# A change to a kernel

A Trainium2 kernel in raw Bass. Each change is traced through the code before it is run; then its result is given, and at the end why.

## The inputs

The reference program's inputs, by name, type and shape:

~~~text
r_dense_features: float32 [512, 128]
ids: int32 [512, 26]
tbl_0: float32 [1250, 128]
tbl_1: float32 [1000, 128]
tbl_2: float32 [1250, 128]
tbl_3: float32 [1250, 128]
tbl_4: float32 [12500, 128]
tbl_5: float32 [1250, 128]
tbl_6: float32 [125000, 128]
tbl_7: float32 [1000, 128]
tbl_8: float32 [12500, 128]
tbl_9: float32 [1250, 128]
tbl_10: float32 [1250, 128]
tbl_11: float32 [1250, 128]
tbl_12: float32 [12500, 128]
tbl_13: float32 [1000, 128]
tbl_14: float32 [12500, 128]
tbl_15: float32 [12500, 128]
tbl_16: float32 [1000, 128]
tbl_17: float32 [12500, 128]
tbl_18: float32 [1250, 128]
tbl_19: float32 [1000, 128]
tbl_20: float32 [1250, 128]
tbl_21: float32 [1000, 128]
tbl_22: float32 [12500, 128]
tbl_23: float32 [1000, 128]
tbl_24: float32 [1250, 128]
tbl_25: float32 [1000, 128]
W_top1: float32 [607, 512]
b_top1: float32 [512]
W_top2: float32 [512, 256]
b_top2: float32 [256]
W_top3: float32 [256, 1]
~~~

## The kernel

This version passes the check below. Lines that stand in the diff are not repeated here, as marked.

~~~python
from contextlib import ExitStack
import numpy as np
import concourse.bass as bass
from concourse import mybir
F32 = mybir.dt.float32
F32R = mybir.dt.float32r
I32 = mybir.dt.int32
ALU = mybir.AluOpType
ACT = mybir.ActivationFunctionType
TABLES = 26
FEATURES = TABLES + 1
# ... lines 12 to 27 stand in the diff
        for g in range(SLOTS):
            for i in range(PAIR_PARTS):
                c = 4 * i + k
                if g >= FEATURES or c >= COLUMNS:
                    yield 32 * k + g, i, None, False
                elif c + 1 <= g <= c + 13:
                    yield 32 * k + g, i, (c, g), False
                elif c + COLUMNS < FEATURES and g != c + COLUMNS:
                    yield 32 * k + g, i, (min(g, c + COLUMNS), max(g, c + COLUMNS)), True
                else:
                    yield 32 * k + g, i, None, False
def pieces():
    whole = [(n * BLOCK, BLOCK) for n in range(7)]
    return whole + [(7 * BLOCK, UNIT), (7 * BLOCK + UNIT, UNIT)]
PIECES = pieces()
def pieces_through(sample):
    return sum(first + count <= sample for first, count in PIECES)
def units_of(turns):
    return [at for at in turns if isinstance(at, int)]
def rests_of(turns):
    return [int(at[1:]) for at in turns if isinstance(at, str)]
def dlrm_program(nc, ids, gathered_tables, hot_ids, hot_tables, dense, w_dense, w_pairs, w2, columns, late_rows, y):
    batch, dim = dense.shape
    P = 128
    tiles, units, blocks = batch // P, batch // UNIT, batch // BLOCK
    tile_blocks, quads = P // BLOCK, BLOCK // 4
    hidden1, hidden2 = w_pairs.shape[2], w2.shape[1]
# ... lines 55 to 63 stand in the diff
        def psum(name, shape):
# ... lines 65 to 74 stand in the diff
        pairs = sbuf("pairs", [P, 2, 2, PAIR_PARTS, P])
        late_sb = sbuf("late_sb", [P, PAIR_PARTS], I32)
        w_pairs_sb = sbuf("w_pairs_sb", [P, PAIR_PARTS, hidden1])
        w_dense_sb = sbuf("w_dense_sb", [P, 2, hidden1])
        w_dense_sum = sbuf("w_dense_sum", [P, hidden1])
        w2_sb = sbuf("w2_sb", [P, n1, hidden2])
        columns_sb = sbuf("columns_sb", [P, n1 + n2 + n2])
        b1_sb, b2_sb, w3_sb = columns_sb[:, 0:n1], columns_sb[:, n1:n1 + n2], columns_sb[:, n1 + n2:n1 + 2 * n2]
        hidden1_t = sbuf("hidden1_t", [P, n1, P])
# ... lines 84 to 94 stand in the diff
        rest_ps = psum("rest_ps", [P, 512])
        gram_ps = psum("gram_ps", [P, 2, quads, SLOTS])
        layer1_ps = psum("layer1_ps", [P, 512])
        layer2_ps = psum("layer2_ps", [P, 2, 512])
        ids_in, dense_in, rows_found = sem("ids_in"), sem("dense_in"), sem("rows_found")
        hot_in = [sem(f"hot_in{n}") for n in range(n_hot)]
        weights_in = sem("weights_in")
        w_dense_summed, start_zeroed = sem("w_dense_summed"), sem("start_zeroed")
        ident_zeroed, ident_made, row_ids_made = sem("ident_zeroed"), sem("ident_made"), sem("row_ids_made")
        hi_made, hi_banked, lo_made, distance_made = sem("hi_made"), sem("hi_banked"), sem("lo_made"), sem("distance_made")
        one_hot_dve, one_hot_act = sem("one_hot_dve"), sem("one_hot_act")
# ... lines 106 to 112 stand in the diff
        gram_done, pairs_act, pairs_dve, folded = sem("gram_done"), sem("pairs_act"), sem("pairs_dve"), sem("folded")
        layer1_done, layer1_out = sem("layer1_done"), sem("layer1_out")
        layer2_done, layer2_out, layer2_out_dve = sem("layer2_done"), sem("layer2_out"), sem("layer2_out_dve")
        layer3_done, y_out, y_stored = sem("layer3_done"), sem("y_out"), sem("y_stored")
        n_weight_loads = 5
        slots = features_t[:, :, :].rearrange("p b s -> p s b")
        first_gathered = 1 + n_hot
        first_rest = first_gathered + TOGETHER * GROUPS
        def ring_at(n):
            return n % RING * BLOCK
        def unit_columns(u):
            at = ring_at(u // 2) + u % 2 * UNIT
            return features_t[:, at:at + UNIT, first_gathered:first_rest]
        def turned_unit(u):
            return turn_ps[:, u % 2, :].rearrange("p (b s) -> p b s", s=TOGETHER * GROUPS)
        def pair_block(n, j, k):
            count = len(range(k, COLUMNS, 4))
            first, size = PIECES[n]
            b, nq = first % P + j, size // 4
            src = gram_ps[32 * j:32 * j + FEATURES, n % 2, 0:nq, 0:2 * COLUMNS].rearrange("p q (h c) -> p q h c", h=2)
            src = src[:, :, :, k:k + 4 * (count - 1) + 1:4].rearrange("p q h i -> p h i q")
# ... lines 134 to 141 stand in the diff
        last_layer1_at = [layer1_ps[:, 0:P], turn_ps[:, 0, 0:P], turn_ps[:, 1, 0:P], rest_ps[:, 0:P]]
        last_layer2_at = [layer2_ps[:, 1, 0:P], gram_ps[:, 0, 0:4, :].rearrange("p q c -> p (q c)")]
        last_layer3_at = gram_ps[0:1, 1, 0:4, :].rearrange("p q c -> p (q c)")
        y_line = y.rearrange("(o b) c -> o (b c)", o=1)
        with nc.Block() as block:
            @block.sync
            def _(sp):
                sp.dma_start(ids_sb[:, :, :], ids).then_inc(ids_in, 16)
# ... lines 150 to 158 stand in the diff
                for t in range(tiles - 2):
                    sp.wait_ge(y_out, t + 1)
                    sp.dma_start(y_line[:, t * P:(t + 1) * P], y_row[0:1, t * P:(t + 1) * P]).then_inc(y_stored, 16)
                sp.wait_ge(y_out, tiles)
                sp.dma_start(y_line[:, (tiles - 2) * P:], y_row[0:1, (tiles - 2) * P:]).then_inc(y_stored, 16)
                sp.wait_ge(y_stored, 16 * (tiles - 1))
# ... lines 165 to 189 stand in the diff
                def place_unit(u):
                    if u // 2 >= RING:
                        act.wait_ge(gram_done, u // 2 - RING + 1)
                    act.wait_ge(turned, u + 1)
                    act.copy(unit_columns(u), turned_unit(u)).then_inc(placed, 1)
                def one_hot_part(i):
                    n, c = hot_list[i]
                    at = act_share.index(i)
# ... lines 198 to 204 stand in the diff
                    nc.scalar.activation(one_hot[:, i % ring, :], distance[:, at % 2, :], ACT.Relu, scale=-1.0,
                                         bias=1.0).then_inc(one_hot_act, 1)
# ... lines 207 to 233 stand in the diff
                        act.wait_ge(dense_turned, 1)
                        nc.scalar.activation(whole_t[:, 0, :], turn_ps[:, 0, :], ACT.Copy).then_inc(dense_copied, 1)
                    if n >= 1:
                        copy_whole(n - 1)
                    if n + 2 < n_hot:
                        high_part(n + 2)
                    for u in units_of(TURN_EARLY.get(n - 1, ())):
                        place_unit(u)
                copy_whole(n_hot - 1)
                act.wait_ge(weights_in, 16 * n_weight_loads)
                def pairs_of_act(n):
                    act.wait_ge(gram_done, n + 1)
                    for j in (0, 1):
                        for k in range(4):
                            last = act.copy(*pair_block(n, j, k))
                    last.then_inc(pairs_act, 1)
                def layer1_relu(t, at):
                    for m in range(n1):
                        if t < tiles - 1:
                            act.wait_ge(layer1_done, (t + 1) * n1)
                        else:
                            act.wait_ge(layer1_done, t * n1 + m + 1)
                        nc.scalar.activation(hidden1_t[:, m, :], at[m], ACT.Relu, bias=b1_sb[:, m:m + 1]).then_inc(layer1_out, 1)
                def layer2_relu(t, at, parts=range(n2)):
                    act.wait_ge(layer2_done, t + 1)
                    for m in parts:
                        nc.scalar.activation(hidden2_t[:, t % 2, m, :], at[m], ACT.Relu, bias=b2_sb[:, m:m + 1]).then_inc(layer2_out, 1)
                def results(t, at):
# ... lines 262 to 268 stand in the diff
                place_unit(7)
                pairs_of_act(3)
                place_unit(8)
                layer1_relu(0, layer1_at)
                place_unit(9)
                pairs_of_act(4)
                layer2_relu(0, layer2_at)
                place_unit(10)
                results(0, layer3_at)
                layer1_relu(1, layer1_at)
                place_unit(11)
                pairs_of_act(5)
                layer2_relu(1, layer2_at)
                results(1, layer3_at)
                place_unit(12)
                place_unit(13)
                pairs_of_act(6)
                layer1_relu(2, layer1_at)
                place_unit(14)
                layer2_relu(2, layer2_at)
                results(2, layer3_at)
                pairs_of_act(7)
                place_unit(15)
                pairs_of_act(8)
                layer1_relu(tiles - 1, last_layer1_at)
                layer2_relu(tiles - 1, last_layer2_at, range(n2 - 1))
                results(tiles - 1, last_layer3_at)
# ... lines 296 to 306 stand in the diff
                        dve.wait_ge(gram_done, n - RING + 1)
                    at = ring_at(n)
                    nc.vector.tensor_copy(slots[:, 0:count, at:at + BLOCK],
                                          whole_t[:, 0:count, n * BLOCK:(n + 1) * BLOCK]).then_inc(whole_placed, 1)
# ... lines 311 to 327 stand in the diff
                        dve.wait_ge(hot_in[n], 32)
# ... lines 329 to 341 stand in the diff
                    place_whole(n)
                dve.wait_ge(weights_in, 16 * n_weight_loads)
                nc.vector.tensor_tensor(w_dense_sum[:, :], w_dense_sb[:, 0, :], w_dense_sb[:, 1, :], ALU.add).then_inc(w_dense_summed, 1)
                dve.wait_ge(whole_made, n_hot)
                def pairs_of_dve(n):
                    dve.wait_ge(gram_done, n + 1)
                    for j in (2, 3):
                        for k in range(4):
                            last = nc.vector.tensor_copy(*pair_block(n, j, k))
                    last.then_inc(pairs_dve, 1)
                def fold(n):
                    dve.wait_ge(pairs_act, n + 1)
                    dve.wait_ge(pairs_dve, n + 1)
                    first, size = PIECES[n]
                    b = first % P
                    both = pairs[:, first // P % 2, :, :, b:b + size]
                    late = late_sb[:, :].rearrange("p (i o) -> p i o", o=1).broadcast_to([P, PAIR_PARTS, size])
# ... lines 359 to 368 stand in the diff
                place_whole(5)
# ... lines 370 to 386 stand in the diff
                fold(8)
                dve.wait_ge(layer2_done, tiles)
                nc.vector.tensor_scalar(hidden2_t[:, (tiles - 1) % 2, n2 - 1, :], last_layer2_at[n2 - 1], b2_sb[:, n2 - 1:n2], 0.0,
                                        ALU.add, ALU.max).then_inc(layer2_out_dve, 1)
            @block.tensor
            def _(pe):
                def turn_unit(u):
                    if u >= 2:
                        pe.wait_ge(placed, u - 1)
                    pe.wait_ge(rows_in[u], 16 * GROUPS)
                    for m in range(GROUPS):
# ... lines 398 to 408 stand in the diff
                            turn_unit(at)
                        else:
                            turn_rest(int(at[1:]))
                def products(n):
                    first, size = PIECES[n]
                    of = first // BLOCK
                    pe.wait_ge(whole_placed, of + 1)
                    pe.wait_ge(last_placed, 1)
                    pe.wait_ge(placed, (first + size) // UNIT)
                    pe.wait_ge(rest_placed, of + 1)
                    if n < 2:
                        pe.wait_ge(whole_made, n_hot - 1 + n)
                    else:
                        pe.wait_ge(pairs_act, n - 1)
                        pe.wait_ge(pairs_dve, n - 1)
                    for q in range(size // 4):
                        for j in range(4):
                            b = ring_at(of) + first % BLOCK + q * 4 + j
                            last = nc.tensor.matmul(gram_ps[32 * j:32 * j + FEATURES, n % 2, q, 0:2 * COLUMNS],
                                                    features_t[:, b, 0:FEATURES],
                                                    features_t[:, b, 0:2 * COLUMNS], start=True, stop=True)
                    last.then_inc(gram_done, 1)
                def layer1_dense(t, m, at):
                    nc.tensor.matmul(at[m], w_dense_sum[:, m * P:(m + 1) * P], whole_t[:, 0, t * P:(t + 1) * P], start=True, stop=False)
                def layer1_pairs(t, m, at):
                    pe.wait_ge(folded, pieces_through((t + 1) * P))
                    for i in range(PAIR_PARTS):
                        last = nc.tensor.matmul(at[m], w_pairs_sb[:, i, m * P:(m + 1) * P], pairs[:, t % 2, 0, i, :],
                                                start=False, stop=(i == PAIR_PARTS - 1))
                    last.then_inc(layer1_done, 1)
                def layer1(t):
                    if t >= 1:
                        pe.wait_ge(layer1_out, t * n1)
                    for m in range(n1):
                        layer1_dense(t, m, layer1_at)
                        layer1_pairs(t, m, layer1_at)
                def layer2(t, at):
                    pe.wait_ge(layer1_out, (t + 1) * n1)
                    if t >= 1:
                        pe.wait_ge(y_out, t)
                    for m in range(n2):
                        for i in range(n1):
                            last = nc.tensor.matmul(at[m], w2_sb[:, i, m * P:(m + 1) * P],
                                                    hidden1_t[:, i, :], start=(i == 0), stop=(i == n1 - 1))
                    last.then_inc(layer2_done, 1)
                def layer3(t, at, of_act=n2):
                    pe.wait_ge(layer2_out, t * n2 + of_act)
                    for i in range(n2):
                        last = nc.tensor.matmul(at, w3_sb[:, i:i + 1], hidden2_t[:, t % 2, i, :], start=(i == 0), stop=(i == n2 - 1))
                    last.then_inc(layer3_done, 1)
# ... lines 459 to 466 stand in the diff
                        pe.wait_ge(one_hot_act, act_share.index(i) + 1)
                    else:
                        pe.wait_ge(one_hot_dve, i + 1 - len([a for a in act_share if a < i]))
# ... lines 470 to 514 stand in the diff
                products(7)
                turn_unit(15)
                products(8)
                pe.wait_ge(layer1_out, (tiles - 1) * n1)
                for m in range(n1):
                    layer1_dense(tiles - 1, m, last_layer1_at)
                for m in range(n1):
                    layer1_pairs(tiles - 1, m, last_layer1_at)
                for i in range(n1):
                    pe.wait_ge(layer1_out, (tiles - 1) * n1 + i + 1)
                    for m in range(n2):
                        last = nc.tensor.matmul(last_layer2_at[m], w2_sb[:, i, m * P:(m + 1) * P],
                                                hidden1_t[:, i, :], start=(i == 0), stop=(i == n1 - 1))
                last.then_inc(layer2_done, 1)
                pe.wait_ge(layer2_out_dve, 1)
                layer3(tiles - 1, last_layer3_at, of_act=n2 - 1)
def kernel(**inputs):
    import numpy as _np
    import concourse.bacc as _bacc
    from concourse import mybir as _mybir
    from concourse.bass_utils import run_bass_kernel_spmd as _run
    nc = _bacc.Bacc("TRN2", target_bir_lowering=False, num_devices=1)
    arrays = {}
    def give(name, a):
        a = _np.ascontiguousarray(a)
        arrays[f"in_{name}"] = a
        return nc.dram_tensor(f"in_{name}", a.shape, _mybir.dt.from_np(a.dtype), kind="ExternalInput").ap()
    w1 = _np.asarray(inputs["W_top1"])
    dim = inputs["r_dense_features"].shape[1]
    pair_row = {}
    for a in range(FEATURES):
        for b in range(a + 1, FEATURES):
            pair_row[a, b] = dim + len(pair_row)
    w_pairs = _np.zeros((128, PAIR_PARTS, w1.shape[1]), w1.dtype)
    late_rows = _np.zeros((128, PAIR_PARTS), _np.int32)
    for p, i, pair, late in pair_places():
        late_rows[p, i] = late
        if pair is not None:
            w_pairs[p, i] = w1[pair_row[tuple(sorted(FEATURE_OF[s] for s in pair))]]
    w_dense = _np.stack([w1[:dim], w1[dim + len(pair_row):]])
    columns = _np.concatenate([_np.asarray(inputs[n]).reshape(-1, 128).T for n in ("b_top1", "b_top2", "W_top3")], axis=1)
# ... lines 556 to 577 stand in the diff
        give("w2", inputs["W_top2"]),
        give("columns", columns),
        give("late_rows", late_rows),
    ]
    y = nc.dram_tensor("y", (inputs["ids"].shape[0], 1), _mybir.dt.float32, kind="ExternalOutput").ap()
    dlrm_program(nc, *args, y)
    r = _run(nc, [arrays], core_ids=[0])
    return r.results[0]["y"]
~~~

## The check

Each version is built for the chip and then run in the instruction-level simulator with its race detector on. The run must end, and the outputs must be finite and agree with the reference within bounds. A version can fail by a data race, a semaphore race, a deadlock, NaN or inf, wrong values, a read of memory that it has not written, or a refusal by the build. The simulator fills memory that was never written with NaN and refuses most reads of bytes that still belong to an earlier tile.

## Change 1, to the kernel above

~~~diff
--- before.py
+++ after.py
@@ -12,16 +12,16 @@
 SLOTS = 32
 COLUMNS = 14
 PAIR_PARTS = 4
-HOT = (1, 7, 13, 16, 19, 21, 23, 25)
-HOT_PARTS = 8
+HOT = (1, 7, 13, 16, 19, 21, 23, 25, 0)
+HOT_PARTS = (8, 8, 8, 8, 8, 8, 8, 8, 10)
 GATHERED = tuple(i for i in range(TABLES) if i not in HOT)
 UNIT, BLOCK = 32, 64
 TOGETHER = 4
 GROUPS = len(GATHERED) // TOGETHER
 REST = len(GATHERED) - TOGETHER * GROUPS
-GATHERS = 2 * GROUPS + 1
+GATHERS = 4 * GROUPS + 1
 RING = 3
-TURN_EARLY = {1: ("r0", 0), 2: (1, "r1"), 3: (2,), 5: (3, "r2"), 6: (4,)}
+TURN_EARLY = {1: ("r0", 0), 2: (1,), 3: (2,), 4: (3, "r1"), 6: (4,), 7: (5,)}
 FEATURE_OF = (0, *(1 + i for i in HOT), *(1 + i for i in GATHERED))
 def pair_places():
     for k in range(4):
@@ -55,9 +55,10 @@
     n1, n2 = hidden1 // P, hidden2 // P
     n_hot = len(HOT)
     ring, table_ring = 8, 4
-    hot_list = [(n, c) for n in range(n_hot) for c in range(HOT_PARTS)]
+    hot_list = [(n, c) for n in range(n_hot) for c in range(HOT_PARTS[n])]
+    max_parts = max(HOT_PARTS)
     act_share = [i for i, (n, c) in enumerate(hot_list) if c == 5]
-    assert GROUPS == 4 and REST * BLOCK == P and hidden1 == 512 and 1 + n_hot + len(GATHERED) == FEATURES
+    assert GROUPS == 4 and REST == 1 and hidden1 == 512 and 1 + n_hot + len(GATHERED) == FEATURES
     with ExitStack() as ctx:
         def sbuf(name, shape, dt=F32):
             return ctx.enter_context(nc.sbuf_tensor(name, shape, dt))
@@ -65,10 +66,10 @@
             return ctx.enter_context(nc.psum_tensor(name, shape, F32))
         def sem(name):
             return ctx.enter_context(nc.semaphore(name))
-        ids_sb = sbuf("ids_sb", [P, blocks + 1, GATHERS], I32)
-        row_at = sbuf("row_at", [P, blocks, GATHERS], I32)
+        ids_sb = sbuf("ids_sb", [P, tiles + 1, GATHERS], I32)
+        row_at = sbuf("row_at", [P, tiles, GATHERS], I32)
         rows = sbuf("rows", [P, units, GROUPS, dim])
-        rest_rows = sbuf("rest_rows", [P, blocks, dim])
+        rest_rows = sbuf("rest_rows", [P, tiles, dim])
         dense_rows = sbuf("dense_rows", [P, tiles, dim])
         whole_t = sbuf("whole_t", [P, 1 + n_hot, batch])
         features_t = sbuf("features_t", [P, RING * BLOCK, SLOTS])
@@ -84,11 +85,11 @@
         hidden2_t = sbuf("hidden2_t", [P, 2, n2, P])
         y_row = sbuf("y_row", [1, batch])
         ident = sbuf("ident", [P, P])
-        row_ids = sbuf("row_ids", [P, HOT_PARTS])
+        row_ids = sbuf("row_ids", [P, 2, max_parts])
         hot_ids_sb = sbuf("hot_ids_sb", [P, n_hot, batch], I32)
-        table_sb = sbuf("table_sb", [P, table_ring, HOT_PARTS * dim])
-        table_hi = sbuf("table_hi", [P, 3, HOT_PARTS * dim], F32R)
-        table_lo = sbuf("table_lo", [P, 3, HOT_PARTS * dim], F32R)
+        table_sb = sbuf("table_sb", [P, table_ring, max_parts * dim])
+        table_hi = sbuf("table_hi", [P, 3, max_parts * dim], F32R)
+        table_lo = sbuf("table_lo", [P, 3, max_parts * dim], F32R)
         distance = sbuf("distance", [P, 2, batch])
         one_hot = sbuf("one_hot", [P, ring, batch], F32R)
         turn_ps = psum("turn_ps", [P, 2, 512])
@@ -106,7 +107,7 @@
         one_hot_used, whole_made = sem("one_hot_used"), sem("whole_made")
         dense_turned, dense_copied = sem("dense_turned"), sem("dense_copied")
         rows_in = [sem(f"rows_in{u}") for u in range(units)]
-        rest_in = [sem(f"rest_in{n}") for n in range(blocks)]
+        rest_in = [sem(f"rest_in{t}") for t in range(tiles)]
         turned, placed = sem("turned"), sem("placed")
         rest_turned, rest_placed = sem("rest_turned"), sem("rest_placed")
         whole_placed, last_placed = sem("whole_placed"), sem("last_placed")
@@ -134,8 +135,17 @@
             return pairs[32 * k:32 * k + FEATURES, first // P % 2, :, 0:count, b:b + 4 * (nq - 1) + 1:4], src
         def hot_bank(n):
             return gram_ps[:, n % 2, :, :].rearrange("p q c -> p (q c)")
-        half_banks = [layer1_ps[:, :], layer2_ps[:, 0, :], layer2_ps[:, 1, :]]
-        half = HOT_PARTS * dim // 2
+        banks = [layer1_ps[:, :], layer2_ps[:, 0, :], layer2_ps[:, 1, :]]
+        banked = [(n, c, min(c + 4, HOT_PARTS[n])) for n in range(n_hot) for c in range(0, HOT_PARTS[n], 4)]
+        def columns_of(c, end):
+            return slice(c * dim, end * dim)
+        def banked_before(n):
+            return len([at for at in banked if at[0] < n])
+        def used_through(n):
+            return sum(HOT_PARTS[:n + 1])
+        def row_id(n, c):
+            kind = sorted(set(HOT_PARTS)).index(HOT_PARTS[n])
+            return row_ids[:, kind, c:c + 1]
         layer1_at = [layer1_ps[:, m * P:(m + 1) * P] for m in range(n1)]
         layer2_at = [layer2_ps[:, 0, m * P:(m + 1) * P] for m in range(n2)]
         layer3_at = layer2_ps[0:1, 0, n2 * P:(n2 + 1) * P]
@@ -150,9 +160,9 @@
                 for n in range(n_hot):
                     sp.dma_start(hot_ids_sb[:, n, :], hot_ids[n:n + 1, :].broadcast_to([P, batch])).then_inc(hot_in[n], 16)
                     if n >= table_ring:
-                        sp.wait_ge(lo_made, 2 * (n - table_ring + 1))
+                        sp.wait_ge(lo_made, banked_before(n - table_ring + 1))
                     if n > 0:
-                        sp.dma_start(table_sb[:, n % table_ring, :], hot_tables[:, n, :]).then_inc(hot_in[n], 16)
+                        sp.dma_start(table_sb[:, n % table_ring, 0:HOT_PARTS[n] * dim], hot_tables[n]).then_inc(hot_in[n], 16)
                 sp.dma_start(w_dense_sb[:, :, :], w_dense.rearrange("c p n -> p c n")).then_inc(weights_in, 16)
                 sp.dma_start(w_pairs_sb[:, :, :], w_pairs).then_inc(weights_in, 16)
                 sp.dma_start(w2_sb[:, :, :], w2.rearrange("(c p) n -> p c n", p=P)).then_inc(weights_in, 16)
@@ -165,25 +175,26 @@
             @block.gpsimd
             def _(pool):
                 nc.gpsimd.memset(ident[:, :], 0.0).then_inc(ident_zeroed, 1)
-                nc.gpsimd.iota(row_ids[:, :], pattern=[[1, HOT_PARTS]], base=0, channel_multiplier=HOT_PARTS,
-                               allow_small_or_imprecise_dtypes=True).then_inc(row_ids_made, 1)
+                for kind, parts in enumerate(sorted(set(HOT_PARTS))):
+                    nc.gpsimd.iota(row_ids[:, kind, 0:parts], pattern=[[1, parts]], base=0, channel_multiplier=parts,
+                                   allow_small_or_imprecise_dtypes=True).then_inc(row_ids_made, 1)
                 pool.wait_ge(ident_zeroed, 1)
                 nc.gpsimd.affine_select(out=ident[:, :], in_=ident[:, :], compare_op=ALU.not_equal, fill=1.0,
                                         base=0, pattern=[[-1, P]], channel_multiplier=1).then_inc(ident_made, 1)
                 pool.wait_ge(rows_found, 1)
-                for n in range(blocks):
-                    pool.indirect_dma_start(rest_rows[:, n, :], None, gathered_tables,
-                                            bass.IndirectOffsetOnAxis(ap=row_at[:, n, GATHERS - 1:GATHERS], axis=0)
-                                            ).then_inc(rest_in[n], 16)
-                    for h in range(2):
+                for t in range(tiles):
+                    pool.indirect_dma_start(rest_rows[:, t, :], None, gathered_tables,
+                                            bass.IndirectOffsetOnAxis(ap=row_at[:, t, GATHERS - 1:GATHERS], axis=0)
+                                            ).then_inc(rest_in[t], 16)
+                    for h in range(4):
                         for m in range(GROUPS):
                             at = h * GROUPS + m
-                            pool.indirect_dma_start(rows[:, 2 * n + h, m, :], None, gathered_tables,
-                                                    bass.IndirectOffsetOnAxis(ap=row_at[:, n, at:at + 1], axis=0)
-                                                    ).then_inc(rows_in[2 * n + h], 16)
+                            pool.indirect_dma_start(rows[:, 4 * t + h, m, :], None, gathered_tables,
+                                                    bass.IndirectOffsetOnAxis(ap=row_at[:, t, at:at + 1], axis=0)
+                                                    ).then_inc(rows_in[4 * t + h], 16)
             @block.scalar
             def _(act):
-                act.dma_start(table_sb[:, 0, :], hot_tables[:, 0, :]).then_inc(hot_in[0], 16)
+                act.dma_start(table_sb[:, 0, 0:HOT_PARTS[0] * dim], hot_tables[0]).then_inc(hot_in[0], 16)
                 act.dma_start(dense_rows[:, :, :], dense.rearrange("(t p) d -> p t d", p=P)).then_inc(dense_in, 16)
                 act.dma_start(columns_sb[:, :], columns).then_inc(weights_in, 16)
                 act.dma_start(late_sb[:, :], late_rows).then_inc(weights_in, 16)
@@ -198,7 +209,7 @@
                     if at >= 2:
                         act.wait_ge(one_hot_act, at - 1)
                     nc.scalar.activation(distance[:, at % 2, :], hot_ids_sb[:, n, :], ACT.Abs, scale=-1.0,
-                                         bias=row_ids[:, c:c + 1]).then_inc(distance_made, 1)
+                                         bias=row_id(n, c)).then_inc(distance_made, 1)
                     if i >= ring:
                         act.wait_ge(one_hot_used, i - ring + 1)
                     act.wait_ge(distance_made, at + 1)
@@ -207,27 +218,31 @@
                 def high_part(n):
                     act.wait_ge(hot_in[n], 32)
                     if n >= 3:
-                        act.wait_ge(one_hot_used, HOT_PARTS * (n - 2))
-                    for h in range(2):
-                        own = slice(h * half, (h + 1) * half)
+                        act.wait_ge(one_hot_used, used_through(n - 3))
+                    made = banked_before(n + 1)
+                    if n > 0:
+                        own = columns_of(0, HOT_PARTS[n])
+                        nc.scalar.activation(table_hi[:, n % 3, own], table_sb[:, n % table_ring, own],
+                                             ACT.Copy).then_inc(hi_made, made - banked_before(n))
+                    for at, (of, c, end) in enumerate(banked):
+                        if of != n:
+                            continue
+                        own = columns_of(c, end)
                         if n == 0:
                             nc.scalar.activation(table_hi[:, n % 3, own], table_sb[:, n % table_ring, own], ACT.Copy).then_inc(hi_made, 1)
-                        elif h == 0:
-                            nc.scalar.activation(table_hi[:, n % 3, :], table_sb[:, n % table_ring, :], ACT.Copy).then_inc(hi_made, 2)
-                        at = 2 * n + h
                         if at >= 3:
                             act.wait_ge(lo_made, at - 2)
-                        act.wait_ge(hi_made, at + 1)
-                        nc.scalar.activation(half_banks[at % 3], table_hi[:, n % 3, own].bitcast(F32), ACT.Copy).then_inc(hi_banked, 1)
+                        act.wait_ge(hi_made, at + 1 if n == 0 else made)
+                        nc.scalar.activation(banks[at % 3][:, 0:(end - c) * dim], table_hi[:, n % 3, own].bitcast(F32), ACT.Copy).then_inc(hi_banked, 1)
                 def copy_whole(n):
-                    act.wait_ge(one_hot_used, HOT_PARTS * (n + 1))
+                    act.wait_ge(one_hot_used, used_through(n))
                     if n == n_hot - 1:
                         act.wait_ge(start_zeroed, 1)
                         act.copy(features_t[:, 0:RING * BLOCK, n + 1], hot_bank(n)[:, 0:RING * BLOCK]).then_inc(last_placed, 1)
                     nc.scalar.activation(whole_t[:, n + 1, :], hot_bank(n), ACT.Copy).then_inc(whole_made, 1)
                 high_part(0)
                 high_part(1)
-                act.wait_ge(row_ids_made, 1)
+                act.wait_ge(row_ids_made, len(set(HOT_PARTS)))
                 for n in range(n_hot):
                     one_hot_part(act_share[n])
                     if n == 1:
@@ -262,7 +277,6 @@
                     act.wait_ge(layer3_done, t + 1)
                     nc.scalar.activation(y_row[0:1, t * P:(t + 1) * P], at, ACT.Copy).then_inc(y_out, 1)
                 pairs_of_act(0)
-                place_unit(5)
                 pairs_of_act(1)
                 place_unit(6)
                 pairs_of_act(2)
@@ -296,11 +310,11 @@
             @block.vector
             def _(dve):
                 dve.wait_ge(ids_in, 16)
-                starts = ids_sb[:, blocks:, :].broadcast_to([P, blocks, GATHERS])
-                nc.vector.tensor_tensor(row_at[:, :, :], ids_sb[:, 0:blocks, :], starts, ALU.add).then_inc(rows_found, 1)
+                starts = ids_sb[:, tiles:, :].broadcast_to([P, tiles, GATHERS])
+                nc.vector.tensor_tensor(row_at[:, :, :], ids_sb[:, 0:tiles, :], starts, ALU.add).then_inc(rows_found, 1)
                 nc.vector.memset(features_t[:, :, FEATURES:SLOTS], 0.0).then_inc(start_zeroed, 1)
                 nc.vector.memset(pairs[:, :, :, :, :], 0.0).then_inc(start_zeroed, 1)
-                dve.wait_ge(row_ids_made, 1)
+                dve.wait_ge(row_ids_made, len(set(HOT_PARTS)))
                 def place_whole(n):
                     count = n_hot if n < RING else 1 + n_hot
                     if n >= RING:
@@ -311,17 +325,18 @@
                 def place_rest(n):
                     if n >= RING:
                         dve.wait_ge(gram_done, n - RING + 1)
-                    dve.wait_ge(rest_turned, n + 1)
-                    at = ring_at(n)
-                    nc.vector.tensor_copy(slots[:, first_rest:FEATURES, at:at + BLOCK],
-                                          rest_ps[:, 0:P].rearrange("p (s b) -> p s b", b=BLOCK)).then_inc(rest_placed, 1)
+                    dve.wait_ge(rest_turned, n // tile_blocks + 1)
+                    at, v = ring_at(n), n % tile_blocks
+                    nc.vector.tensor_copy(features_t[:, at:at + BLOCK, first_rest],
+                                          rest_ps[:, v * BLOCK:(v + 1) * BLOCK]).then_inc(rest_placed, 1)
                 def low_part(n):
-                    for h in range(2):
-                        own = slice(h * half, (h + 1) * half)
-                        at = 2 * n + h
+                    for at, (of, c, end) in enumerate(banked):
+                        if of != n:
+                            continue
+                        own = columns_of(c, end)
                         dve.wait_ge(hi_banked, at + 1)
                         nc.vector.tensor_tensor(table_lo[:, n % 3, own], table_sb[:, n % table_ring, own],
-                                                half_banks[at % 3], ALU.subtract).then_inc(lo_made, 1)
+                                                banks[at % 3][:, 0:(end - c) * dim], ALU.subtract).then_inc(lo_made, 1)
                 low_part(0)
                 for i, (n, c) in enumerate(hot_list):
                     if c == 0:
@@ -329,13 +344,14 @@
                     if i not in act_share:
                         if i >= ring:
                             dve.wait_ge(one_hot_used, i - ring + 1)
-                        nc.vector.tensor_scalar(one_hot[:, i % ring, :], hot_ids_sb[:, n, :], row_ids[:, c:c + 1],
+                        nc.vector.tensor_scalar(one_hot[:, i % ring, :], hot_ids_sb[:, n, :], row_id(n, c),
                                                 None, ALU.is_equal).then_inc(one_hot_dve, 1)
                     if c == 1 and n + 1 < n_hot:
                         low_part(n + 1)
                     if c == 4:
                         for r in rests_of(TURN_EARLY.get(n - 1, ())):
-                            place_rest(r)
+                            for of in range(2 * r, min(2 * r + 2, RING)):
+                                place_rest(of)
                 dve.wait_ge(dense_copied, 1)
                 dve.wait_ge(whole_made, n_hot - 1)
                 for n in range(RING):
@@ -359,10 +375,10 @@
                     nc.vector.copy_predicated(both[:, 0], late, both[:, 1]).then_inc(folded, 1)
                 pairs_of_dve(0)
                 fold(0)
+                place_rest(3)
                 place_whole(3)
                 pairs_of_dve(1)
                 fold(1)
-                place_rest(3)
                 place_whole(4)
                 pairs_of_dve(2)
                 fold(2)
@@ -370,17 +386,17 @@
                 pairs_of_dve(3)
                 fold(3)
                 place_rest(4)
+                place_rest(5)
                 place_whole(6)
                 pairs_of_dve(4)
                 fold(4)
-                place_rest(5)
                 place_whole(7)
                 pairs_of_dve(5)
                 fold(5)
                 place_rest(6)
+                place_rest(7)
                 pairs_of_dve(6)
                 fold(6)
-                place_rest(7)
                 pairs_of_dve(7)
                 fold(7)
                 pairs_of_dve(8)
@@ -398,11 +414,11 @@
                         out = turned_unit(u)[:, :, m * TOGETHER:(m + 1) * TOGETHER].rearrange("p b s -> p s b")
                         last = nc.tensor.transpose(out, rows[:, u, m, :], ident[:, :])
                     last.then_inc(turned, 1)
-                def turn_rest(n):
-                    if n >= 1:
-                        pe.wait_ge(rest_placed, n)
-                    pe.wait_ge(rest_in[n], 16)
-                    nc.tensor.transpose(rest_ps[:, 0:P], rest_rows[:, n, :], ident[:, :]).then_inc(rest_turned, 1)
+                def turn_rest(t):
+                    if t >= 1:
+                        pe.wait_ge(rest_placed, tile_blocks * t)
+                    pe.wait_ge(rest_in[t], 16)
+                    nc.tensor.transpose(rest_ps[:, 0:P], rest_rows[:, t, :], ident[:, :]).then_inc(rest_turned, 1)
                 def turn(turns):
                     for at in turns:
                         if isinstance(at, int):
@@ -459,8 +475,8 @@
                 for i, (n, c) in enumerate(hot_list):
                     if c == 0 and n >= 2:
                         pe.wait_ge(whole_made, n - 1)
-                    if c % (HOT_PARTS // 2) == 0:
-                        at = 2 * n + c // (HOT_PARTS // 2)
+                    if c % 4 == 0:
+                        at = banked_before(n) + c // 4
                         pe.wait_ge(hi_made, at + 1)
                         pe.wait_ge(lo_made, at + 1)
                     if i in act_share:
@@ -470,45 +486,41 @@
                     nc.tensor.matmul(hot_bank(n), table_hi[:, n % 3, c * dim:(c + 1) * dim],
                                      one_hot[:, i % ring, :], start=(c == 0), stop=False)
                     nc.tensor.matmul(hot_bank(n), table_lo[:, n % 3, c * dim:(c + 1) * dim],
-                                     one_hot[:, i % ring, :], start=False, stop=(c == HOT_PARTS - 1)).then_inc(one_hot_used, 1)
-                    if c == HOT_PARTS - 1 and n == 0:
+                                     one_hot[:, i % ring, :], start=False, stop=(c == HOT_PARTS[n] - 1)).then_inc(one_hot_used, 1)
+                    if c == HOT_PARTS[n] - 1 and n == 0:
                         pe.wait_ge(ident_made, 1)
                         pe.wait_ge(dense_in, 16)
                         for t in range(tiles):
                             last = nc.tensor.transpose(turn_ps[:, 0, t * P:(t + 1) * P], dense_rows[:, t, :], ident[:, :])
                         last.then_inc(dense_turned, 1)
-                    if c == HOT_PARTS - 1 and n in TURN_EARLY:
+                    if c == HOT_PARTS[n] - 1 and n in TURN_EARLY:
                         pe.wait_ge(dense_copied, 1)
                         turn(TURN_EARLY[n])
                 products(0)
-                turn_unit(5)
                 products(1)
-                turn_rest(3)
                 turn_unit(6)
                 products(2)
                 turn_unit(7)
                 products(3)
-                turn_rest(4)
+                turn_rest(2)
                 turn_unit(8)
                 pe.wait_ge(w_dense_summed, 1)
                 layer1(0)
                 turn_unit(9)
                 products(4)
                 layer2(0, layer2_at)
-                turn_rest(5)
                 turn_unit(10)
                 layer3(0, layer3_at)
                 layer1(1)
                 turn_unit(11)
                 products(5)
                 layer2(1, layer2_at)
-                turn_rest(6)
+                turn_rest(3)
                 layer3(1, layer3_at)
                 turn_unit(12)
                 turn_unit(13)
                 products(6)
                 layer1(2)
-                turn_rest(7)
                 turn_unit(14)
                 layer2(2, layer2_at)
                 layer3(2, layer3_at)
@@ -556,22 +568,23 @@
     tables = [_np.asarray(inputs[f"tbl_{i}"]) for i in range(TABLES)]
     ids = _np.asarray(inputs["ids"])
     four = TOGETHER * GROUPS
-    by_unit = ids[:, list(GATHERED[:four])].reshape(-1, 2, UNIT, GROUPS, TOGETHER).transpose(4, 2, 0, 1, 3).reshape(128, -1, 2 * GROUPS)
-    by_block = ids[:, list(GATHERED[four:])].reshape(-1, BLOCK, REST).transpose(2, 1, 0).reshape(128, -1, 1)
+    by_unit = ids[:, list(GATHERED[:four])].reshape(-1, 4, UNIT, GROUPS, TOGETHER).transpose(4, 2, 0, 1, 3).reshape(128, -1, 4 * GROUPS)
+    by_tile = ids[:, GATHERED[four]].reshape(-1, 128).T[:, :, None]
     starts = _np.cumsum([0] + [tables[i].shape[0] for i in GATHERED])[:-1].astype(_np.int32)
-    unit_starts = _np.repeat(starts[:four].reshape(GROUPS, TOGETHER).T, UNIT, axis=0)
-    block_starts = _np.repeat(starts[four:], BLOCK)[:, None]
-    table_starts = _np.concatenate([unit_starts, unit_starts, block_starts], axis=1)
-    gather_ids = _np.concatenate([by_unit, by_block], axis=2)
-    hot_tables = _np.zeros((len(HOT), 128 * HOT_PARTS, dim), w1.dtype)
-    for n, i in enumerate(HOT):
-        hot_tables[n, :tables[i].shape[0]] = tables[i]
-    hot_tables = hot_tables.reshape(len(HOT), 128, -1).transpose(1, 0, 2)
+    unit_starts = _np.tile(_np.repeat(starts[:four].reshape(GROUPS, TOGETHER).T, UNIT, axis=0), 4)
+    tile_starts = _np.full((128, 1), starts[four])
+    table_starts = _np.concatenate([unit_starts, tile_starts], axis=1)
+    gather_ids = _np.concatenate([by_unit, by_tile], axis=2)
+    hot_tables = []
+    for i, parts in zip(HOT, HOT_PARTS):
+        padded = _np.zeros((128 * parts, dim), w1.dtype)
+        padded[:tables[i].shape[0]] = tables[i]
+        hot_tables.append(padded.reshape(128, parts * dim))
     args = [
         give("ids", _np.concatenate([gather_ids, table_starts[:, None]], axis=1)),
         give("gathered_tables", _np.concatenate([tables[i] for i in GATHERED])),
         give("hot_ids", ids.T[list(HOT)]),
-        give("hot_tables", hot_tables),
+        [give(f"tbl_{i}", table) for i, table in zip(HOT, hot_tables)],
         give("dense", inputs["r_dense_features"]),
         give("w_dense", w_dense),
         give("w_pairs", w_pairs),
~~~

### Trace

**Step 1. The hunks in order.**
- Constants: `HOT` gains table 0, so `n_hot` is 9. `HOT_PARTS` becomes a tuple ending in 10. GATHERED has 17 entries, GROUPS 4, REST 1, GATHERS 17. TURN_EARLY is changed.
- `hot_list`, `max_parts`, and the assert.
- `ids_sb`, `row_at`, `rest_rows` are per tile. `row_ids` is [P,2,10]. The three table buffers widen to 1280 floats per slot.
- `rest_in` is one semaphore per tile.
- `banked`, `banked_before`, `used_through`, `row_id` replace `half`.
- sync: table loads per table, ring wait by `banked_before`.
- gpsimd: two iotas, gathers per tile.
- scalar: `row_id`, `high_part`, `copy_whole` waits, `row_ids_made` 2; the later `place_unit(5)` is removed.
- vector: `place_rest`, `low_part`, the placement of rests.
- tensor: `turn_rest` per tile, hot loop counts, `turn_unit(5)` and several `turn_rest` calls moved or removed.
- Host: ids, starts, and tables given as a list.

**Step 2. Space.** Batch is 512: tiles 4, units 16, blocks 8, and dim is 128. Taking n2 = 2, bytes per partition are: rows 32768, rest_rows 2048, dense_rows 2048, whole_t 20480, features_t 24576, pairs 8192, w_pairs 8192, w_dense 4096 + 2048, w2 4096, hidden1_t 2048, hidden2_t 2048, y_row 2048, ident 512, hot_ids 18432, table_sb 20480, table_hi and table_lo 30720, distance 4096, one_hot 16384, small ones about 740. The total is 206052. The Trainium skill's SBUF page gives about 208 KiB usable, or 212992, so it fits. PSUM stays at 2+1+2+1+2 = 8 banks.

**Step 3. Slots.** Slot 0 is dense, 1 to 9 hot, 10 to 25 gathered, 26 rest. `first_gathered` = 10 and `first_rest` = 26. `features_t[:, at:at + BLOCK, first_rest]` writes slot 26, matching FEATURE_OF. Host `by_tile` gives the 128 samples of a tile on partitions. In `by_unit`, h counts units in a tile, matching `rows[:, 4 * t + h, m, :]`. These indices agree.

**Step 4. Banked pieces.** `banked` holds two entries for each n from 0 to 7 and three for n = 8: (0,4), (4,8), (8,10), at = 16, 17, 18. Widths are 512, 512 and 256 floats, at most one bank. `hi_made` for n = 1 rises by 2 to 4, for n = 8 by 3 to 19. PE at n = 8, c = 8 computes at = 16 + 2 = 18 and waits for 19 on both counters. They can be met.
Could `high_part(8)` stall? ACT runs it at loop n = 6. Its last piece waits `lo_made` >= 16, which `low_part(7)` supplies at DVE n = 6, c = 1; that needs `hi_banked` 16, made at ACT loop n = 5. There is no cycle.

**Step 5. Ring reuse.** The table load for n = 4 waits `banked_before(1)` = 2, and n = 8 waits `banked_before(5)` = 10. Each low part follows `hi_banked`, so both readers of the old slot are finished. `high_part(8)` waits `used_through(5)` = 48 uses before overwriting hi slot 2, last used by n = 5. `table_lo` is written after `hi_banked`, hence after the same wait. One-hot slots still follow `i - ring + 1`.

**Step 6. Row ids.** Two iotas write disjoint kinds with multipliers 8 and 10, each adding 1. ACT and DVE wait for 2, which is the full total. `row_id(8, c)` picks kind 1, and c runs to 9 of 10 columns.

**Step 7. Early turns.** Units 0, 1, 2, 3, 4, 5 are turned after tables 1, 2, 3, 4, 6, 7. ACT places them at loop n = 2, 3, 4, 5, 7, 8, all below 9. `turn_unit(5)` waits `placed` 4, and unit 3 is placed at n = 5. Removing the late `place_unit(5)` and `turn_unit(5)` leaves the count whole, since `turn_unit(6)` waits 5.

**Step 8. Rests.** At DVE n = 2, r0 gives `place_rest(0)` and (1). At n = 5, r1 gives range(2, 3), so (2). `turn_rest(1)` waits 2. `place_rest(3)` comes after `fold(0)` and waits `gram_done` >= 1. `products(3)` waits `rest_placed` 4. `turn_rest(2)` also waits 4. Blocks 4 and 5 are placed after `fold(3)`, needing `rest_turned` 3, and `products(4)` needs 5. `turn_rest(3)` waits 6. Blocks 6 and 7 come after `fold(5)`; `gram_done` 5 for block 7 is already reached. `products(6)` waits 7, and `products(7)` and (8) wait 8. No cycle appears.

**Step 9. Gram banks after the hot phase.** `hot_bank(n)` is `gram_ps[:, n % 2]`, a mapping tied to the parity of n. Which hot tables occupy the banks last? With `n_hot` = 9, table 7 is in bank 1 and table 8 in bank 0. The earlier count of 8 left table 6 in bank 0 and 7 in bank 1.

The unchanged wait in `products` is:
`if n < 2: pe.wait_ge(whole_made, n_hot - 1 + n)`.
For n = 0 this is `whole_made` >= 8, so tables 0 to 7 are copied. `products(0)` writes `gram_ps[..., 0, q, ...]`, bank 0, which holds table 8. The copy of table 8 raises `whole_made` to 9. With eight tables the value 7 did cover table 6, so only the new odd count breaks the pairing.

**Step 10. Does another wait of `products(0)` cover that copy?**
- `last_placed` >= 1: `copy_whole(8)` first does `act.copy(features_t..., hot_bank(n)[:, 0:RING * BLOCK]).then_inc(last_placed, 1)`, then a separate `activation(whole_t[:, n + 1, :], hot_bank(n), ACT.Copy).then_inc(whole_made, 1)`. The first increment precedes the second read.
- `whole_placed` >= 1: DVE's `place_whole(0)` follows `dve.wait_ge(whole_made, n_hot - 1)`, again 8. DVE's wait for `n_hot` stands after the RING loop.
- `placed` >= 2 and `rest_placed` >= 1 are met early; even unit 5 is placed before `copy_whole(8)`.
- In the PE hot loop, n = 8 waits `whole_made` 7. Nothing later in it waits for 9.

So PE may start writing bank 0 once the 192-column copy ends, while ACT's 512-column read of the same bank is still to run. `products(0)` writes partitions 32j to 32j+26 for all four j, columns 0 to 27 of each 32, so it hits both the same bytes and the same bank and quadrants. The Trainium skill's PSUM page says a TensorE write and a ScalarE read of one bank and quadrant at once raise a collision, and that hardware does not arbitrate.

**Step 11. Remaining places.** `products(1)` waits `whole_made` 9 and is safe in bank 1. DVE's `place_whole(3)`, which reads the tenth row of `whole_t`, follows the wait for `n_hot`. The last layer's `rest_ps` follows `rest_placed` 8.

**Step 12. Weighing.** Counts, space and turn order hold up. The one fault is the write of `products(0)` to gram bank 0, unordered with ACT's read of table 8 from it. No semaphore path joins them, so a race detector should report it on any schedule. Wrong values in `whole_t[:, 9, :]` could only follow from it. The forecast is a data race.

Verdict before the run: it fails with a data race (chance of passing: 4 in 100).

### Result

The version failed with a data race.

~~~text
PsumBankConflict: PSUM bank conflict (core 0): PE WRITE(gram_ps) and the earlier Activation READ(gram_ps) both use PSUM bank 3, partitions 0-31, and nothing orders them: the earlier instruction is Activation instruction #68 and engine PE is only synchronized with Activation instructions through #67.
Prior Instruction I-460 : ACT Activation out=[dt.float32@whole_t_set+4608:[[5120, 128], [1, 512]]] in=[dt.float32@gram_ps_set:[[1024, 128], [1, 512]], 0, 1, 0] func=ActivationFunctionType.Copy  update:S[whole_made]++1
Current Instruction I-1275 :  PE Matmult wait:S[whole_made]>=8 out=[dt.float32@gram_ps_set:[[1024, 27], [1, 28]]] in=[dt.float32@features_t_set:[[6144, 128], [1, 28]], dt.float32@features_t_set:[[6144, 128], [1, 27]]] start_tensor_calc=True stop_tensor_calc=True tile_size=(128, 32) tile_position=(0, 0) 
~~~

## Trying a fix

Steps 9 and 10 found this fault. Activation instruction #68, I-460, is table 8's `whole_t` copy out of gram_ps's first bank, PSUM bank 3; I-1275 is `products(0)` writing there after only `whole_made` >= 8. The copy's own increment makes 9, so both early products should wait for `n_hot`.

~~~diff
--- before.py
+++ after.py
@@ -434,5 +434,5 @@
                     pe.wait_ge(rest_placed, of + 1)
                     if n < 2:
-                        pe.wait_ge(whole_made, n_hot - 1 + n)
+                        pe.wait_ge(whole_made, n_hot)
                     else:
                         pe.wait_ge(pairs_act, n - 1)
~~~

The wait for 9 puts both hot banks' copies before any product. It cannot deadlock: `copy_whole(8)` needs only the hot matmuls, issued before `products(0)`, and `start_zeroed`, and `products(0)` already waits for its `last_placed`. No space or count changes, and `products(1)` waited for 9 before. The risk left is a second fault hidden in the new rest order, early turns or host layout, none of which shows in a recount. Chance of passing: 90 in 100.

The patched version passed the check.

The run confirms that the wait for 9 orders the write after table 8's second read and that no second fault shows in the simulator; the patched version was not run on a chip. The patch cures the fault. The overlap of `products(0)` with that copy, which it removes, was the fault itself, and `products(1)` waits for nothing new. Another place is `copy_whole`: with the `whole_t` copy issued first, `last_placed` would cover both reads.

## Why change 1 failed

The rule comes from the Trainium skill's PSUM page: a TensorE write and a ScalarE read of one bank and quadrant at once collide, colliding reads mostly return wrong data, and the run ends in status 1004. The `last_placed` increment directly precedes table 8's second read of the bank, so overlap on a chip is likely (not run).

The trace in hindsight. Steps 9 and 10 decided it and hold: the parity of `n_hot`, the wait of 8, and `last_placed` raised before the second read. Step 2 takes n2 = 2 by inference. The message settles that no other wait orders the pair. The patched version, which differs in one wait of `products`, passed, so the check found no fault in space, counts or turn order.

To carry over. When a change alters the number of items that alternate over two PSUM banks, recompute which bank the last items occupy and compare it with the count that the next user of each bank waits for. A semaphore raised by an earlier read of the same bank does not cover a later one.
